# A change to a kernel

A Trainium2 kernel in Tile for eight cores. Each change is traced through the code before it is run; then its result is given, and at the end why.

## The inputs

From the reference program:

~~~python
kernel_name = 'mk_conv_preact_d2_conv_nchw512_e6a6fe'
~~~

The reference program's inputs, by name, type and shape, before any split over the cores:

~~~text
x: bfloat16 [16, 512, 64, 64]
L0_conv_K_w: bfloat16 [49, 512]
L0_conv_K_b: bfloat16 [49]
L0_conv_conv0_w: bfloat16 [512, 512]
L0_conv_conv0_b: bfloat16 [512]
L0_conv_ln_w: bfloat16 [512, 7, 7]
L0_conv_ln_b: bfloat16 [512, 7, 7]
L0_conv_conv1_w: bfloat16 [512, 512]
L0_conv_conv1_b: bfloat16 [512]
L1_conv_WA: bfloat16 [128, 512]
L1_conv_bA: bfloat16 [128]
L1_conv_WB: bfloat16 [128, 512]
L1_conv_bB: bfloat16 [128]
L1_conv_WV: bfloat16 [128, 512]
L1_conv_bV: bfloat16 [128]
L1_conv_WR: bfloat16 [512, 128]
L1_conv_bR: bfloat16 [512]
~~~

## The kernel

This version passes the check below.

~~~python
import numpy as np
from concourse import bass, mybir
from concourse.replica_groups import get_cc_xor_peer_info
F32 = mybir.dt.float32
BF = mybir.dt.bfloat16
ALU = mybir.AluOpType
ACTF = mybir.ActivationFunctionType
AX = mybir.AxisListType
N_CORES = 8
NB = 2
CB = 4
HW = 4096
KK = 49
def input_shard_spec():
    return {"x": (("core_a", "core_b", "hbm"), None, None, None)}
def bc(ap, *shape):
    return ap.to_broadcast(list(shape))
def kernel(tc, ins, outs):
    nc = tc.nc
    out = outs[0].rearrange("b (k p) h w -> b k p (h w)", p=128)
    xin = ins["x"].rearrange("b (k p) h w -> b k p (h w)", p=128)
    eye_np = np.eye(128, dtype=np.float32)
    grp_np = np.kron(np.eye(8), np.ones((16, 16))).astype(np.float32) / 16.0
    m8_np = np.tile(np.eye(8, dtype=np.float32), (16, 1))
    eye_d = nc.inline_tensor(eye_np, name="eyec")
    grp_d = nc.inline_tensor(grp_np, name="grpc")
    m8_d = nc.inline_tensor(m8_np, name="m8c")
    from contextlib import ExitStack
    with ExitStack() as es:
        cst = es.enter_context(tc.sbuf_pool(name="cst", bufs=1))
        big = es.enter_context(tc.sbuf_pool(name="big", bufs=1))
        wrk = es.enter_context(tc.sbuf_pool(name="wrk", bufs=2))
        ps = es.enter_context(tc.psum_pool(name="ps", bufs=1))
        dram = es.enter_context(tc.tile_pool(name="dram", bufs=1, space=bass.MemoryType.DRAM))
        es.enter_context(nc.allow_non_contiguous_dma(reason="small weight loads"))
        land = dram.tile([7, NB, CB, 128, HW], BF, name="land")
        cc = es.enter_context(tc.collective(replica_groups=[list(range(8))], shared_outs=[land[:]], sems=NB * CB))
        def ptile(shape, dt, tag, bufs):
            return ps.tile(shape, dt, name=tag, tag=tag, bufs=bufs)
        eye = cst.tile([128, 128], BF, name="eye")
        eyef = cst.tile([128, 128], F32, name="eyef")
        grp = cst.tile([128, 128], F32, name="grp")
        m8 = cst.tile([128, 8], F32, name="m8")
        grpn = cst.tile([128, 128], F32, name="grpn")
        zero = cst.tile([128, 1], BF, name="zero")
        nc.vector.memset(zero[:], 0.0)
        onesf = cst.tile([128, 128], F32, name="onesf")
        onesb = cst.tile([128, 128], BF, name="onesb")
        allf = cst.tile([128, 128], F32, name="allf")
        xs_t = [big.tile([128, CB, HW], BF, name=f"x{b}") for b in range(NB)]
        nc.sync.dma_start(out=eyef[:], in_=eye_d[:, :])
        for k in range(CB):
            nc.sync.dma_start(out=xs_t[0][:, k, :], in_=xin[0, k])
        st_a = big.tile([128, HW], BF, name="st_a", tag="cvn")
        st_b = big.tile([128, 8 * 7 * 64], BF, name="st_b", tag="D", bufs=3)
        kw_n = st_b[:KK, 0:512]
        w_n = [st_a[:, 2048 * i:2048 * (i + 1)].rearrange("p (o c) -> p o c", c=512) for i in range(2)]
        wabv_n = st_b[:, 512:2048].rearrange("p (i c) -> p i c", c=512)
        wr_n = st_b[:, 2048:2560].rearrange("p (o c) -> p o c", c=128)
        nc.scalar.dma_start(out=grp[:], in_=grp_d[:, :])
        nc.scalar.dma_start(out=kw_n, in_=ins["L0_conv_K_w"][:, :])
        nc.scalar.dma_start(out=m8[:], in_=m8_d[:, :])
        for i, wn in enumerate(("L0_conv_conv0_w", "L0_conv_conv1_w")):
            nc.scalar.dma_start(out=w_n[i], in_=ins[wn].rearrange("(o p) c -> p o c", p=128))
        def colvec(name):
            t = cst.tile([128, 4], BF, name=name + "_b")
            nc.scalar.dma_start(out=t[:], in_=ins[name][:].rearrange("(k p) -> p k", p=128))
            f = cst.tile([128, 4], F32, name=name + "_f")
            nc.vector.tensor_copy(f[:], t[:])
            return f
        b0 = colvec("L0_conv_conv0_b")
        b1 = colvec("L0_conv_conv1_b")
        bR = colvec("L1_conv_bR")
        lnw = cst.tile([128, 4, KK], BF, name="lnw")
        lnb = cst.tile([128, 4, KK], BF, name="lnb")
        nc.scalar.dma_start(out=lnw[:], in_=ins["L0_conv_ln_w"].rearrange("(k p) i j -> p k (i j)", p=128))
        nc.scalar.dma_start(out=lnb[:], in_=ins["L0_conv_ln_b"].rearrange("(k p) i j -> p k (i j)", p=128))
        babv = cst.tile([1, 384], BF, name="babv")
        for i, n in enumerate(("L1_conv_bA", "L1_conv_bB", "L1_conv_bV")):
            nc.scalar.dma_start(out=babv[:, i * 128:(i + 1) * 128], in_=ins[n][:].rearrange("(a m) -> a m", a=1))
        for i, wn in enumerate(("L1_conv_WA", "L1_conv_WB", "L1_conv_WV")):
            nc.scalar.dma_start(out=wabv_n[:, i], in_=ins[wn][:, :])
        nc.scalar.dma_start(out=wr_n, in_=ins["L1_conv_WR"].rearrange("(o p) c -> p o c", p=128))
        for k in range(CB):
            nc.sync.dma_start(out=xs_t[1][:, k, :], in_=xin[1, k])
        nc.vector.tensor_scalar(grpn[:], grp[:], 1.0 / HW, None, ALU.mult)
        nc.vector.tensor_copy(eye[:], eyef[:])
        nc.vector.memset(onesf[:], 1.0)
        epst = cst.tile([128, 1], F32, name="epst")
        nc.vector.memset(epst[:], 1e-5)
        nc.vector.memset(onesb[:], 1.0)
        nc.vector.memset(allf[:], 1.0 / 128.0)
        def transposed(nat, rows, cols, dst_slice):
            nblk = (cols + 127) // 128
            t = ptile([128, 4, 128], BF, "tp", 2)
            for j in range(nblk):
                nc.tensor.transpose(t[:, j, :rows], nat[:, j * 128:(j + 1) * 128], eye[:rows, :rows])
            nc.scalar.copy(dst_slice, t[:, :nblk, :rows])
        kwT = cst.tile([128, 4, KK], BF, name="kwT")
        w0T = cst.tile([128, 4, 512], BF, name="w0T")
        w1T = cst.tile([128, 4, 512], BF, name="w1T")
        wabvT = cst.tile([128, 4, 384], BF, name="wabvT")
        wrT = cst.tile([128, 512], BF, name="wrT")
        transposed(kw_n, KK, 512, kwT[:])
        def late_weights():
            for i, dst in enumerate((w0T, w1T)):
                for o in range(4):
                    transposed(w_n[i][:, o], 128, 512, dst[:, :, o * 128:(o + 1) * 128])
            for i in range(3):
                transposed(wabv_n[:, i], 128, 512, wabvT[:, :, i * 128:(i + 1) * 128])
            for o in range(4):
                transposed(wr_n[:, o], 128, 128, wrT[:, o * 128:(o + 1) * 128].rearrange("p (a f) -> p a f", a=1))
        def finish_stats(t2, n, gmat, m_out, r_out, tagp):
            pst = ptile([128, 2, n], F32, "lg", 3)
            nc.tensor.matmul(pst[:].rearrange("p a n -> p (a n)"), gmat, t2.rearrange("p a n -> p (a n)"), start=True, stop=True)
            nc.vector.tensor_copy(m_out, pst[:, 0])
            var = wrk.tile([128, n], F32, name=tagp + "var")
            nc.vector.tensor_tensor(var[:], m_out, m_out, ALU.mult)
            nc.vector.tensor_tensor(var[:], pst[:, 1], var[:], ALU.subtract)
            nc.vector.tensor_scalar(var[:], var[:], 0.0, None, ALU.max)
            nc.scalar.activation(var[:], var[:], ACTF.Ln, bias=epst[:])
            nc.scalar.activation(r_out, var[:], ACTF.Exp, scale=-0.5)
        def moments(t2, j, mv):
            nc.vector.tensor_copy(t2[:, 0, j:j + 1], mv[:, 0:1])
            nc.vector.scalar_tensor_tensor(t2[:, 1, j:j + 1], mv[:, 0:1], mv[:, 0:1], mv[:, 1:2], ALU.mult, ALU.add)
        zrow = cst.tile([1, 98], BF, name="zrow")
        nc.vector.memset(zrow[:], 0.0)
        def front(b, S):
            x = xs_t[b]
            m4 = wrk.tile([128, CB], F32, name="m4")
            r4 = wrk.tile([128, CB], F32, name="r4")
            kws = wrk.tile([128, CB, KK], BF, name="kws")
            t2 = wrk.tile([128, 2, CB], F32, name="s1t2")
            for k in range(CB):
                st = wrk.tile([128, 8, 6], F32, name="s1st")
                for j in range(8):
                    nc.vector.bn_stats(st[:, j, :], x[:, k, j * 512:(j + 1) * 512])
                    if j % 4 == 3:
                        yield
                mv = wrk.tile([128, 2], F32, name="s1mv")
                nc.vector.bn_aggr(mv[:], st[:].rearrange("p a b -> p (a b)"))
                moments(t2, k, mv)
            finish_stats(t2[:], CB, grp[:], m4[:], r4[:], "s1")
            for k in range(CB):
                nc.vector.tensor_scalar(kws[:, k, :], kwT[:, k, :], r4[:, k:k + 1], None, ALU.mult)
            L = big.tile([128, 32, KK], F32, name="L", tag="L")
            for jj in range(4):
                pk = ptile([128, 8, KK], F32, "lg", 3)
                for j in range(8):
                    n0 = (jj * 8 + j) * 128
                    for k in range(CB):
                        nc.tensor.matmul(pk[:, j, :], x[:, k, n0:n0 + 128], kws[:, k, :], start=k == 0, stop=k == 3)
                nc.scalar.copy(L[:, jj * 8:(jj + 1) * 8, :], pk[:])
                yield
            m1 = wrk.tile([128, KK], F32, name="m1")
            nc.vector.tensor_reduce(m1[:], L[:].rearrange("p j k -> p k j"), AX.X, ALU.max)
            pm = ptile([KK, 128], F32, "lg", 3)
            nc.tensor.transpose(pm[:], m1[:], eyef[:])
            m49 = wrk.tile([KK, 1], F32, name="m49")
            nc.vector.tensor_reduce(m49[:], pm[:], AX.X, ALU.max)
            dm = wrk.tile([KK, KK], F32, name="dm")
            nc.vector.tensor_scalar(dm[:], eyef[:KK, :KK], m49[:], None, ALU.mult)
            pb = ptile([128, KK], F32, "lg", 3)
            nc.tensor.matmul(pb[:], onesf[:KK, :], dm[:], start=True, stop=True)
            mb = wrk.tile([128, KK], F32, name="mb")
            nc.vector.tensor_copy(mb[:], pb[:])
            nc.vector.tensor_tensor(L[:], L[:], bc(mb[:].rearrange("p (a k) -> p a k", a=1), 128, 32, KK), ALU.subtract)
            P = wrk.tile([128, 32, KK], BF, name="P", bufs=1)
            nc.scalar.activation(P[:], L[:], ACTF.Exp)
            yield
            acc = ptile([128, 5, KK], F32, "acc", 1)
            xTs = {}
            def trans(jj):
                tp = ptile([128, 2, 512], BF, "tp", 2)
                for j in range(2):
                    n0 = (jj * 2 + j) * 128
                    for k in range(CB):
                        nc.tensor.transpose(tp[:, j, k * 128:(k + 1) * 128], x[:, k, n0:n0 + 128], eye[:])
                if b == 0:
                    if jj % 8 == 0:
                        xTs["h"] = big.tile([128, 8, 2, 512], BF, name="xTw", tag="xs", bufs=2)
                    xT = xTs["h"][:, jj % 8]
                else:
                    xT = wrk.tile([128, 2, 512], BF, name="xT", tag="xT", bufs=2)[:]
                nc.scalar.copy(xT, tp[:])
                return xT
            xT_l = [trans(jj) for jj in range(16)] if b == 0 else None
            for jj in range(16):
                xT = xT_l[jj] if b == 0 else trans(jj)
                for j in range(2):
                    jt = jj * 2 + j
                    for k in range(CB):
                        nc.tensor.matmul(acc[:, k, :], xT[:, j, k * 128:(k + 1) * 128], P[:, jt, :],
                                         start=jt == 0 and k == 0, stop=jt == 31, skip_group_check=True)
                    nc.tensor.matmul(acc[:, 4, :], onesb[:], P[:, jt, :], start=False, stop=jt == 31,
                                     skip_group_check=True)
                yield
            if b == 0:
                late_weights()
            rs = wrk.tile([128, KK], F32, name="rs")
            nc.vector.reciprocal(rs[:], acc[:, 4, :])
            fm = wrk.tile([128, CB, KK], F32, name="fm", bufs=1)
            nc.vector.tensor_tensor(fm[:], acc[:, :4, :], bc(rs[:].rearrange("p (a k) -> p a k", a=1), 128, CB, KK), ALU.mult)
            f = wrk.tile([128, CB, KK], BF, name="f", bufs=1)
            for k in range(CB):
                nc.vector.tensor_scalar(f[:, k, :], fm[:, k, :], m4[:, k:k + 1], r4[:, k:k + 1], ALU.subtract, ALU.mult)
            ph = ptile([128, CB, KK], F32, "lg", 3)
            for o in range(CB):
                for k in range(CB):
                    nc.tensor.matmul(ph[:, o, :], w0T[:, k, o * 128:(o + 1) * 128], f[:, k, :], start=k == 0, stop=k == 3)
            yield
            h = wrk.tile([128, CB, KK], F32, name="h", bufs=1)
            nc.vector.tensor_tensor(h[:], ph[:], bc(b0[:].rearrange("p (k a) -> p k a", a=1), 128, CB, KK), ALU.add)
            st = wrk.tile([128, 6], F32, name="lst")
            nc.vector.bn_stats(st[:], h[:].rearrange("p a b -> p (a b)"))
            mv = wrk.tile([128, 2], F32, name="lmv")
            nc.vector.bn_aggr(mv[:], st[:])
            t2 = wrk.tile([128, 2, 1], F32, name="lt2")
            moments(t2, 0, mv)
            g = wrk.tile([128, 1], F32, name="lgm")
            r = wrk.tile([128, 1], F32, name="lgr")
            finish_stats(t2[:], 1, allf[:], g[:], r[:], "l")
            nc.vector.tensor_scalar(h[:], h[:], g[:, 0:1], r[:], ALU.subtract, ALU.mult)
            nc.vector.tensor_tensor(h[:], h[:], lnw[:], ALU.mult)
            nc.vector.tensor_tensor(h[:], h[:], lnb[:], ALU.add)
            hr = wrk.tile([128, CB, KK], BF, name="hr", bufs=1)
            nc.vector.tensor_scalar(hr[:], h[:], 0.0, None, ALU.max)
            yield
            pg = ptile([128, CB, KK], F32, "lg", 3)
            for o in range(CB):
                for k in range(CB):
                    nc.tensor.matmul(pg[:, o, :], w1T[:, k, o * 128:(o + 1) * 128], hr[:, k, :], start=k == 0, stop=k == 3)
            yield
            G = wrk.tile([128, CB, 7, 14], BF, name="G", bufs=1)
            nc.vector.memset(G[:, :, :, 0:7], 0.0)
            gf = wrk.tile([128, CB, KK], F32, name="gf", bufs=1)
            nc.vector.tensor_tensor(gf[:], pg[:], bc(b1[:].rearrange("p (k a) -> p k a", a=1), 128, CB, KK), ALU.add)
            for dy in range(7):
                nc.vector.tensor_tensor(G[:, :, :, 13 - dy], gf[:, :, 7 * dy:7 * dy + 7],
                                        bc(r4[:].rearrange("p (k a) -> p k a", a=1), 128, CB, 7), ALU.mult)
            gt = dram.tile([8 * 64 * 98 + 98], BF, name="gtaps", bufs=2)
            gtv = gt[:8 * 64 * 98].rearrange("(c k g t) -> c k g t", c=8, k=CB, g=16)
            for k in range(CB):
                nc.sync.dma_start(out=gtv[:, k], in_=G[:, k].rearrange("p w t -> p (w t)"))
            nc.sync.dma_start(out=gt[8 * 64 * 98:].rearrange("(p f) -> p f", p=1), in_=zrow[:])
            cy = wrk.tile([128, CB], F32, name="cy")
            nc.vector.tensor_reduce(cy[:], G[:].rearrange("p k a w -> p k (a w)"), AX.X, ALU.add)
            nc.vector.scalar_tensor_tensor(cy[:], cy[:], -1.0, m4[:], ALU.mult, ALU.mult)
            GS = big.tile([128, 64 * 98], BF, name="GS", tag="L")
            for s in range(14):
                o0 = 13 - s
                nc.sync.dma_start(out=GS[8 * s:8 * s + 8, :],
                                  in_=gt[o0:o0 + 8 * 64 * 98].rearrange("(c f) -> c f", c=8))
            S.update(x=x, m4=m4, cy=cy, GS=GS)
            yield
        PW = 68
        NR = 9
        PL = NR * PW
        RUN = 8 * PW + 4
        def conv(b, S):
            x, m4, cy, GS = S["x"], S["m4"], S["cy"], S["GS"]
            ysum, yss = S["ysum"], S["yss"]
            def load(k):
                xp = big.tile([128, 8, NR, PW], BF, name="xp", tag="xp", bufs=2)
                xr = x[:, k, :].rearrange("p (j e w) -> p e j w", e=8, w=64)
                nc.vector.tensor_copy(xp[:, 3:8, 0:8, 4:], xr[:, 0:5])
                nc.vector.tensor_copy(xp[:, 0:3, 1:9, 4:], xr[:, 5:8])
                mk = m4[:, k:k + 1]
                for dst in (xp[:, :, :, 0:4], xp[:, 0:3, 0, 4:], xp[:, 3:8, 8, 4:]):
                    zb = bc(zero[:].rearrange("p (a b) -> p a b", a=1) if len(dst.shape) == 3
                            else zero[:].rearrange("p (a b c) -> p a b c", a=1, b=1), *dst.shape)
                    nc.vector.tensor_scalar(dst, zb, mk, None, ALU.add)
                xpf = xp[:].rearrange("p a r w -> p (a r w)")
                xs = big.tile([128, 16 * RUN + 8], BF, name="xs", tag="xs", bufs=2)
                for s in range(14):
                    o0 = (s % 8) * PL + (s // 8) * PW
                    nc.sync.dma_start(out=xs[8 * s:8 * s + 8, :16 * RUN], in_=xpf[:, o0:o0 + RUN])
                return xs
            def taps(k, hh):
                D = big.tile([128, 8 * 7, 8, 8], BF, name="D", tag="D", bufs=3)
                src = GS[:112, (k * 16 + hh * 8) * 98:(k * 16 + hh * 8 + 8) * 98].rearrange("p (a t) -> p a t", t=14)[:, :, 0:8]
                for c in range(8):
                    nc.vector.tensor_scalar(D[:112, :, c, :], src, m8[:112, c:c + 1], None, ALU.mult)
                return D
            xs_n = load(0)
            Dn = taps(0, 0)
            for k in range(CB):
                xs = xs_n
                cvn = big.tile([128, HW], BF, name="cvn", tag="cvn")
                for G2 in range(8):
                    if G2 % 4 == 0:
                        D = Dn
                        nk, nh = (k, 1) if G2 == 0 else (k + 1, 0)
                        if nk < CB:
                            Dn = taps(nk, nh)
                    if G2 == 1 and k + 1 < CB:
                        xs_n = load(k + 1)
                    pc = ptile([128, 512], F32, "cv", 2)
                    for w in range(7):
                        for t in range(2):
                            g = 2 * G2 + t
                            st = g * RUN + w + 1
                            nc.tensor.matmul(
                                pc[64 * t:64 * t + 64, :],
                                D[:112, (g % 8) * 7 + w].rearrange("p c u -> p (c u)"),
                                xs[:112, st:st + 8 * PW].rearrange("p (r w) -> p r w", w=PW)[:, :, :64],
                                start=w == 0, stop=w == 6, tile_position=(0, 64 * t), skip_group_check=True)
                    stg = wrk.tile([128, 512], BF, name="stg", bufs=3)
                    nc.scalar.copy(stg[:], pc[:])
                    for t in range(2):
                        g = 2 * G2 + t
                        nc.sync.dma_start(out=cvn[g:128:16, :], in_=stg[64 * t:64 * t + 64, :])
                    yield
                xv = x[:, k, :].rearrange("p (r u w) -> p u r w", u=8, w=64)
                cv = cvn[:].rearrange("p (u r w) -> p u r w", u=8, w=64)
                for i in range(8):
                    nc.vector.scalar_tensor_tensor(xv[:, i], cv[:, i], cy[:, k:k + 1], xv[:, i], ALU.add, ALU.add,
                                                   accum_out=ysum[:, k, i:i + 1])
                for i in range(4):
                    junk = wrk.tile([128, 1024], BF, name="junk", bufs=1)
                    nc.scalar.activation(junk[:], x[:, k, i * 1024:(i + 1) * 1024], ACTF.Square,
                                         accum_out=yss[:, k, i:i + 1])
        def back(b, S):
            y, ysum, yss = S["x"], S["ysum"], S["yss"]
            ws = wrk.tile([128, CB, 384], BF, name="ws", bufs=1)
            nm = wrk.tile([128, CB], BF, name="nm")
            t2 = wrk.tile([128, 2, CB], F32, name="s2t2")
            nc.vector.tensor_reduce(t2[:, 0], ysum[:], AX.X, ALU.add)
            nc.vector.tensor_reduce(t2[:, 1], yss[:], AX.X, ALU.add)
            m = wrk.tile([128, CB], F32, name="s2m")
            r = wrk.tile([128, CB], F32, name="s2r")
            finish_stats(t2[:], CB, grpn[:], m[:], r[:], "s2")
            nc.vector.tensor_scalar(nm[:], m[:], -1.0, None, ALU.mult)
            for k in range(CB):
                nc.vector.tensor_scalar(ws[:, k, :], wabvT[:, k, :], r[:, k:k + 1], None, ALU.mult)
            pbr = ptile([1, 384], F32, "lg", 3)
            for k in range(CB):
                nc.tensor.matmul(pbr[:], nm[:, k:k + 1], ws[:, k, :], start=k == 0, stop=k == 3)
            brow = wrk.tile([1, 384], BF, name="brow", bufs=1)
            nc.vector.tensor_tensor(brow[:], pbr[:], babv[:], ALU.add)
            yield
            V = big.tile([128, HW], BF, name="V", tag="xp", bufs=2)
            pgd = ptile([128, 128], F32, "acc", 1)
            for jj in range(8):
                vn = wrk.tile([128, 4, 128], BF, name="vn")
                for j in range(4):
                    jt = jj * 4 + j
                    n0 = jt * 128
                    pq = ptile([128, 3, 128], F32, "lg", 3)
                    pqf = pq[:].rearrange("p a b -> p (a b)")
                    for k in range(CB):
                        nc.tensor.matmul(pqf, y[:, k, n0:n0 + 128], ws[:, k, :], start=k == 0, stop=False)
                    nc.tensor.matmul(pqf, onesb[0:1, :], brow[:], start=False, stop=True)
                    nmx = wrk.tile([128, 2], F32, name="nmx", bufs=4)
                    nc.vector.tensor_reduce(nmx[:], pq[:, 1:3, :], AX.X, ALU.max, negate=True)
                    eb = wrk.tile([128, 2, 128], BF, name="eb", bufs=4)
                    sm = wrk.tile([128, 2], F32, name="sm", bufs=4)
                    for t in range(2):
                        nc.scalar.activation(eb[:, t, :], pq[:, 1 + t, :], ACTF.Exp, bias=nmx[:, t:t + 1],
                                             accum_out=sm[:, t:t + 1])
                    rsm = wrk.tile([128, 2], F32, name="rsm", bufs=4)
                    nc.vector.reciprocal(rsm[:], sm[:])
                    a = wrk.tile([128, 128], BF, name="a", bufs=4)
                    nc.vector.tensor_scalar(a[:], pq[:, 0, :], rsm[:, 0:1], None, ALU.mult)
                    nc.vector.tensor_scalar(vn[:, j, :], eb[:, 1, :], rsm[:, 1:2], None, ALU.mult)
                    nc.tensor.matmul(pgd[:], a[:], eb[:, 0, :], start=jt == 0, stop=jt == 31)
                    if j < 3:
                        yield
                tv = ptile([128, 4, 128], BF, "tp", 2)
                for j in range(4):
                    nc.tensor.transpose(tv[:, j, :], vn[:, j, :], eye[:])
                nc.scalar.copy(V[:, jj * 512:(jj + 1) * 512], tv[:].rearrange("p a b -> p (a b)"))
                yield
            gd = wrk.tile([128, 128], BF, name="gd", bufs=1)
            nc.vector.tensor_copy(gd[:], pgd[:])
            pm = ptile([128, 512], F32, "lg", 3)
            nc.tensor.matmul(pm[:], gd[:], wrT[:], start=True, stop=True)
            m2T = wrk.tile([128, 512], BF, name="m2T", bufs=1)
            nc.vector.tensor_copy(m2T[:], pm[:])
            for k in range(CB):
                for j in range(8):
                    po = ptile([128, 512], F32, "lg", 3)
                    nc.tensor.matmul(po[:], m2T[:, k * 128:(k + 1) * 128], V[:, j * 512:(j + 1) * 512], start=True, stop=True)
                    sl = y[:, k, j * 512:(j + 1) * 512]
                    nc.vector.scalar_tensor_tensor(sl, po[:], bR[:, k:k + 1], sl, ALU.add, ALU.add)
                    if j == 7:
                        ship(b, k, y)
                    yield
        def ship(b, k, y):
            slot = cc.sems[b * CB + k]
            for arm in tc.SwitchCoreId([mybir.EngineType.Pool], n=128):
                r = arm.logical % 8
                if r == 0:
                    base = arm.logical
                    inc = sum(bin(get_cc_xor_peer_info(base + q, q).peer_dma_mask).count("1") for q in range(1, 8))
                    nc.gpsimd.dma_start(out=out[b, k], in_=y[:, k, :])
                    if b == 0 and k == 0:
                        cc.wait_entry_barrier(synchronizes=[])
                    cc.wait_inc(slot, inc, acquire=[land[:, b, k]])
                    for q in range(1, 8):
                        for i in range(4):
                            nc.gpsimd.dma_start(out=out[2 * q + b, k, 32 * i:32 * i + 32], in_=land[q - 1, b, k, 32 * i:32 * i + 32])
                else:
                    pi = get_cc_xor_peer_info(arm.logical, r)
                    cc.remote_dma(land[r - 1, b, k], y[:, k, :], remote_sem=slot, pid=pi.peer_pid,
                                  routing_id=pi.peer_routing_id, dma_engine_mask=pi.peer_dma_mask)
        def drain(g):
            for _ in g:
                pass
        def weave(main, aux, every):
            for i, _ in enumerate(main):
                if i % every == every - 1:
                    next(aux, None)
        SS = [{}, {}]
        for b in range(NB):
            SS[b]["ysum"] = wrk.tile([128, CB, 8], F32, name="ysum")
            SS[b]["yss"] = wrk.tile([128, CB, 4], F32, name="yss")
        drain(front(0, SS[0]))
        f1 = front(1, SS[1])
        weave(conv(0, SS[0]), f1, 1)
        drain(f1)
        c1 = conv(1, SS[1])
        weave(back(0, SS[0]), c1, 4)
        drain(c1)
        drain(back(1, SS[1]))
~~~

## The check

Each version is built for the chip and then run in the instruction-level simulator with its race detector on. The run must end, and the outputs must be finite and agree with the reference within bounds. A version can fail by a data race, a semaphore race, a deadlock, NaN or inf, wrong values, a read of memory that it has not written, or a refusal by the build. The simulator fills memory that was never written with NaN and refuses most reads of bytes that still belong to an earlier tile. Tile gives a tile its slot at its first write; tiles of one tag take their slots in the order in which the code first writes them, while other ready work may be reordered; a deadlock over slots is found when the kernel is built.

## Change 1, to the kernel above

~~~diff
--- before.py
+++ after.py
@@ -415,6 +415,8 @@
         for b in range(NB):
             SS[b]["ysum"] = wrk.tile([128, CB, 8], F32, name="ysum")
             SS[b]["yss"] = wrk.tile([128, CB, 4], F32, name="yss")
+        ET = mybir.EngineType
+        es.enter_context(tc.manual_schedule(engines={ET.PE, ET.Activation, ET.DVE, ET.SP}))
         drain(front(0, SS[0]))
         f1 = front(1, SS[1])
         weave(conv(0, SS[0]), f1, 1)
~~~

### Trace

1. The diff has one hunk with two lines. `ET = mybir.EngineType` is a name. `es.enter_context(tc.manual_schedule(engines={ET.PE, ET.Activation, ET.DVE, ET.SP}))` is entered after the loads and the `ysum`/`yss` tile() calls, and before `drain(front(0, SS[0]))`. No tile, tag, bank, shape, index or semaphore changes. What it touches is the order in which four queues issue; Pool is left out.

2. Meaning of the line. The builder's body for `manual_schedule` is not printed. From its name and argument, instructions of the listed engines stay in the order in which the code writes them. The Trainium skill's PSUM page says the ScalarE and VectorE queues are strict FIFO, so a blocked instruction holds all later ones on its queue. The question is whether the written order is feasible for every tag, where a tile gets its slot at its first write.

3. Tag "xs", two slots. `front(0)` makes two `xTw` tiles (jj 0 and 8), read before `front(0)` ends. In conv, `load(2)` is written at k=1, G2=1, and `xs0` was last read at k=0, G2=7. Every old reader precedes the new writer, so this tag is feasible.

4. Tag "D", three slots. `st_b` is last read in `late_weights()` in `front(0)`. D(0,0) and D(0,1) take the other two slots, and D(1,0) takes that of `st_b`. D(2,1), at k=2 G2=0, needs the slot of D(1,0), last read at k=1 G2=3. Feasible taken alone.

5. Tags "cvn" and "xp". `cvn` of k+1 is first written by SP after the adds of k in text order. `V` holds one "xp" slot through `back(0)`; with a free pool `load(1)` and `load(2)` of conv(1) share the other. No inversion is forced here.

6. Tag "L" has the one slot of pool `big` (bufs=1): `L = big.tile([128, 32, KK], F32, name="L", tag="L")` and `GS = big.tile([128, 64 * 98], BF, name="GS", tag="L")`. The first-write order is L(0), GS(0), L(1), GS(1). conv(0) reads GS(0) in `taps`. Does L(1) get written in text before the last read of GS(0)?

7. Counting `weave(conv(0), SS[0]), f1, 1)`: each conv yield advances f1 once. The statistics of f1 give 2 yields for each of 4 k, that is 8. The ninth advance runs `finish_stats`, `kws`, then jj=0 with `nc.scalar.copy(L[:, jj * 8:(jj + 1) * 8, :], pk[:])`. It follows conv yield index 8, which is k=1, G2=0.

8. By then taps (0,0), (0,1), (1,0) and (1,1) are written. Still ahead in text are (2,0) at k=1 G2=4, (2,1) at k=2 G2=0, (3,0) at k=2 G2=4 and (3,1) at k=3 G2=0. All read GS(0) on DVE. So the Activation copy into L(1) must wait for DVE work written sixteen conv yields later.

9. Can DVE reach taps(3,1) while Activation stands at that copy? The next Activation entries in text are `nc.scalar.copy(stg[:], pc[:])` for k=1, G2=1 onward, all behind it. `pc` has `"cv", 2`: PE can fill G2=1 and G2=2, but G2=3 needs the bank of G2=1, whose evacuation is a blocked stg copy. SP then has no stg rows for `cvn`, so the DVE adds of k=1, `nc.vector.scalar_tensor_tensor(xv[:, i], cv[:, i], ...`, cannot run. taps(2,1) and (3,1) come after those adds on DVE.

10. The loop closes: the L(1) copy waits for release of GS(0); that release waits for taps(3,1); taps(3,1) waits for the k=1 adds; the adds wait for `cvn`; `cvn` waits for stg copies; those follow the L(1) copy on Activation. Without the hunk, stg copies that are ready may pass the blocked copy, which explains how the earlier version runs with the same text.

11. Pool: `ship` keeps its wait increments and remote writes, and nothing there changes. Data values and access dependencies are unchanged, so no new race shows.

12. Weighing: the cycle of step 10 does not depend on timing, being fixed by text order and one slot, and slots are settled at build. The remaining doubt is whether `manual_schedule` keeps strict text order. The forecast is a deadlock found over the "L" slot.

Verdict before the run: it deadlocks (chance of passing: 8 in 100).

### Result

The version deadlocked.

~~~text
concourse.bass_interp.DeadlockException: Deadlock detected!
Tile L_1251 (needed by I-1285, InstTensorCopy from kernel.py::153) is waiting for a slot of tag 'L' (without tag= or offset=, a tile's tag is its name) of pool 'big' (bufs=1); all of that tag's slots are held by GS_900.
Tile cv_1413 (needed by I-1414, InstMatmult from kernel.py::303) is waiting for a slot of tag 'cv' (without tag= or offset=, a tile's tag is its name) of pool 'ps' (bufs=2); all of that tag's slots are held by cv_1307, cv_1360.
If the tiles on a line above must be live at the same time, raise bufs= for their tag or give some of them another tag.
Core 0, ins I-1323, InstTensorCopy from kernel.py::309 deadlocked waiting for instruction I-1285, InstTensorCopy from kernel.py::153 to start in instruction I-1323
Core 0, ins I-1324, InstDMACopy from kernel.py::312 deadlocked waiting for instruction I-1323, InstTensorCopy from kernel.py::309 to complete in instruction I-1324
Core 0, ins I-1325, InstDMACopy from kernel.py::312 deadlocked waiting for instruction I-1323, InstTensorCopy from kernel.py::309 to complete in instruction I-1325
Core 0, ins I-1325, InstDMACopy from kernel.py::312 deadlocked waiting for instruction I-1324, InstDMACopy from kernel.py::312 to start in instruction I-1325
Core 0, ins I-1359, InstTensorCopy from kernel.py::153 deadlocked waiting for instruction I-1323, InstTensorCopy from kernel.py::309 to start in instruction I-1359
Core 0, ins I-1376, InstTensorCopy from kernel.py::309 deadlocked waiting for instruction I-1359, InstTensorCopy from kernel.py::153 to start in instruction I-1376
Core 0, ins I-1376, InstTensorCopy from kernel.py::309 deadlocked waiting for instruction I-1323, InstTensorCopy from kernel.py::309 to start in instruction I-1376
Core 0, ins I-1377, InstDMACopy from kernel.py::312 deadlocked waiting for instruction I-1325, InstDMACopy from kernel.py::312 to start in instruction I-1377
[cut]
~~~

## Trying a fix

Steps 7 to 10 found it: L_1251, needed by the line-153 copy I-1285, waits for GS_900, while stg copy I-1323 stands behind I-1285 and cv_1307 and cv_1360 stay held. The repair is to write L(1) after taps(3,1); the weave interval does this without another slot.

~~~diff
--- before.py
+++ after.py
@@ -420,5 +420,5 @@
         drain(front(0, SS[0]))
         f1 = front(1, SS[1])
-        weave(conv(0, SS[0]), f1, 1)
+        weave(conv(0, SS[0]), f1, 3)
         drain(f1)
         c1 = conv(1, SS[1])
~~~

With interval 3, the ninth advance of f1 follows conv yield index 26; taps(3,1) is written before index 24. So every GS(0) reader precedes the first L(1) copy. No tile grows. Tags xs, D, cvn, cv, lg, tp and acc also release in text order. The remaining risk is tag xp: V holds one slot through back(0), so conv(1) needs the other slot chosen by availability, not by strict rotation. The pool's free-slot rule makes that risk small. Chance of passing: 88 in 100.

The patched version passed the check.

The run confirms that interval 3 breaks the cycle and that tag xp leaves a free slot for conv(1); nothing was run on a chip. Writing L(1) after `taps(3,1)` is needed only while the two tiles share one slot; the message also names a larger `bufs=` or another tag. The patch cures the fault and keeps the whole change. It gives up overlap in the text: `f1` gets 10 advances beside conv(0) instead of up to 32, and the rest is drained afterwards. Another place, not run, is to keep interval 1 for the eight statistics yields and hold only the ninth until `taps(3,1)` is written.

## Why change 1 failed

The rule comes from the code and the message: once queues must keep written order, a first write that waits for a slot holds up every later instruction on its queue until a tile of that tag is released. If every release it could use depends on an instruction held up behind it, directly or through other queues, the build deadlocks. Here the last read of GS(0), `taps(3,1)`, depends on `stg` copies behind the first copy into L(1). In the passing kernel, ready `stg` copies could likely be ordered ahead of the blocked copy.

On a chip. The build stops while the instructions are being ordered, so no program exists and nothing reaches a chip.

The trace in hindsight. Steps 6 to 10 decided it and hold, with the counts of 8 statistics yields, index 8 and index 24. Step 9 stops DVE at the k=1 adds; the `m1` reduction of L, written at the thirteenth advance after index 12, already stops it earlier, which leaves the cycle intact. Step 2 rested on the unprinted body of `manual_schedule`; the message settles that ACT keeps text order.

To carry over. When a change pins engines to written order in a kernel that interleaves two generators, list each tag's first writes and last reads in text order, and look for a first write that comes before the last reads of the tiles in all of the tag's slots. Such a write only waits if one of those tiles can be released without anything behind it; it deadlocks if every release depends on an instruction queued behind it.
